# A change to a kernel

A Trainium2 kernel in raw Bass. Each change is traced through the code before it is run; then its result is given, and at the end why.

## The inputs

From the reference program:

~~~python
kernel_name = 'mk_recurrent_d1_jaxref_r8_22ec8c'
~~~

The reference program's inputs, by name, type and shape:

~~~text
L0_attn_x: float32 [4, 1024, 128]
L0_attn_Wqkv: float32 [384, 128]
L0_attn_Wout: float32 [128, 128]
L0_ffn_wqkv: float32 [2, 128, 1536]
L0_ffn_q_scale: float32 [2, 64]
L0_ffn_k_scale: float32 [2, 64]
L0_ffn_wo: float32 [2, 512, 128]
L0_ffn_ln_g: float32 [2, 128]
L0_ffn_ln_b: float32 [2, 128]
L0_ffn_w1: float32 [2, 128, 682]
L0_ffn_b1: float32 [2, 682]
L0_ffn_w2: float32 [2, 341, 128]
L0_ffn_b2: float32 [2, 128]
~~~

## The kernel

This version passes the check below. Parts that the changes do not touch are left out, as marked.

~~~python
from contextlib import ExitStack
import numpy as np
import concourse.bass as bass
from concourse import mybir
from concourse.alu_op_type import AluOpType as ALU
ACT = mybir.ActivationFunctionType
AX_X = mybir.AxisListType.X
F32 = mybir.dt.float32
F32R = mybir.dt.float32r
BF16 = mybir.dt.bfloat16
I32 = mybir.dt.int32
P = 128
BATCH, SEQ, DIM = 4, 1024, 128
TOKENS = BATCH * SEQ
TILES = TOKENS // P
TPB = SEQ // P
CHUNK = 512
CHUNKS = TOKENS // CHUNK
CPB = SEQ // CHUNK
ROW = SEQ + 1
DEPTH = 2
HEADS, HD, WIN = 8, 64, 64
INNER = HEADS * HD
HID = int(DIM * 4 * 2 / 3)
PARTS = [(c, min(P, HID - c)) for c in range(0, HID, P)]
NPART = len(PARTS)
AH, AHD, ABLK = 16, 8, 32
GROUPS, INGRP = 4, 4
BLKS = P // ABLK
VW = AHD + 1
NEG = -1e30
EPS = 1e-5
MAGIC = float(0x5F3759DF)
def live(n, k, count):
    return not isinstance(n, int) or 0 <= n + k < count
def wait(eng, sem, value):
    if not isinstance(value, int) or value > 0:
        eng.wait_ge(sem, value)
def steps(eng, first, start, stop, last, step):
    for n in range(first, start):
        step(n, n % 2)
    with eng.Fori(0, (stop - start) // 2) as it:
        for u in range(2):
            step(it * 2 + (start + u), (start + u) % 2)
    for n in range(stop, last + 1):
        step(n, n % 2)
def pairs(eng, count, body):
    body(0)
    with eng.Fori(1, count) as it:
        body(it)
def build(nc, a, out):
    with ExitStack() as ctx:
        def sb(name, shape, dt=F32):
            return ctx.enter_context(nc.sbuf_tensor(name, shape, dt))
        def sem(name):
            return ctx.enter_context(nc.semaphore(name))
        X = sb("X", [P, TOKENS])
        XS = [sb(f"XS{i}", [P, BATCH * ROW]) for i in range(2)]
        D = sb("D", [P, TOKENS])
        A_OUT = sb("A_OUT", [P, TOKENS])
# ... lines 61 to 63 left out
        mean_w = sb("mean_w", [P, P])
        mean_c = sb("mean_c", [P, 1])
# ... lines 66 to 85 left out
        split = sb("split", [P, 2, 2, CHUNK], F32R)
        sq = sb("sq", [P, 2, CHUNK])
        rstd = sb("rstd", [P, TILES])
        newt = sb("newt", [P, 2, TILES])
        tA = sb("tA", [P, CHUNK])
# ... lines 91 to 98 left out
        V = sb("V", [P, 2, INNER])
        VB = sb("VB", [P, 2, INNER])
# ... lines 101 to 122 left out
        ps = ctx.enter_context(nc.psum_tensor("ps", [P, 8, CHUNK], F32))
# ... lines 124 to 141 left out
        ln_mean = sem("ln_mean")
        ln_centred = sem("ln_centred")
        ln_squared = sem("ln_squared")
        ln_var = sem("ln_var")
        ln_rstd = sem("ln_rstd")
        ln_diag = sem("ln_diag")
        ln_bcast = sem("ln_bcast")
        ln_scaled = sem("ln_scaled")
        xs_dma = sem("xs_dma")
        ffn_hi = sem("ffn_hi")
        ffn_lo = sem("ffn_lo")
        ffn_g = sem("ffn_g")
        ffn_a = sem("ffn_a")
        ffn_gelu = sem("ffn_gelu")
        ffn_hid = sem("ffn_hid")
        ffn_y = sem("ffn_y")
# ... lines 158 to 199 left out
        l_exp = sem("l_exp")
        l_rinv = sem("l_rinv")
        l_prob = sem("l_prob")
        l_pT = sem("l_pT")
        l_pTe = sem("l_pTe")
        l_o = sem("l_o")
        l_oe = sem("l_oe")
        l_y = sem("l_y")
        gate_x = sem("gate_x")
        gate_silu = sem("gate_silu")
        gate_mul = sem("gate_mul")
        gate_out = sem("gate_out")
        stored = sem("stored")
        block = ctx.enter_context(nc.Block())
        def x_before_local(L):
            return CHUNKS + L * (TILES + CHUNKS)
        def x_before_ffn(L):
            return x_before_local(L) + TILES
        N_CONST = 9
        N_FFN = 3 + NPART
        NEWTON = 12
        def xs_before_local(L):
            return 32 * (CHUNKS + L * (TILES + CHUNKS))
        def xs_before_ffn(L):
            return xs_before_local(L) + 32 * TILES
        SPLITS_BEFORE_L = [L * TILES for L in range(DEPTH)]
        def shifted(xs, j, width):
            per = SEQ // width
            return xs[:, bass.ds((j // per) * ROW + (j % per) * width, width)]
        def part(t, j, width):
            return t[:, bass.ds(j * width, width)]
        def hd(ap):
            return ap.rearrange("p (h d) -> p h d", h=HEADS)
        @block.sync
        def _(sp):
            for j in range(CHUNKS):
                sp.dma_start(part(D, j, CHUNK), part(a["xT"], j, CHUNK)).then_inc(lnx_in, 16)
            loads = [(ident[:], a["ident"]), (raw[:, 0:4 * P], a["awt"][:, 0:4 * P]), (mask_in, a["masks"]),
                     (hmask[:], a["hmask"]), (pmask[:], a["pmask"]), (arot[:], a["arot"]),
                     (awv[:], a["awt"][:, 4 * P:5 * P]), (awo[:], a["awo"]), (ltab[:], a["ltab"])]
            for dst, src in loads:
                sp.dma_start(dst, src).then_inc(const_in, 16)
            def load_attn(L):
                sp.dma_start(raw[:], a["wqkv"][L]).then_inc(attn_in, 16)
                sp.dma_start(scales[:], a["scales"][L]).then_inc(attn_in, 16)
            def load_wo(L):
                sp.dma_start(wo[:], a["wo"][L].rearrange("(c p) n -> p c n", p=P)).then_inc(wo_in, 16)
            def load_ffn(L):
                sp.dma_start(raw1[:], a["w1"][L]).then_inc(ffn_in, 16)
                for c, (u, n) in enumerate(PARTS):
                    sp.dma_start(w2[0:n, c, :], a["w2"][L, u:u + n, :]).then_inc(ffn_in, 16)
                sp.dma_start(vecs[:], a["vecs"][L]).then_inc(ffn_in, 16)
                sp.dma_start(b1[:], a["b1"][L]).then_inc(ffn_in, 16)
            def held(value):
                return value if isinstance(value, int) else sp.snap(value)
            def copy_shifted(xs, j, width, done):
                per = SEQ // width
                col, src, done = held((j // per) * ROW + (j % per) * width), held(j * width), held(done)
                late = held(col + 1)
                sp.wait_ge(x_new, done)
                sp.dma_start(xs[0:64, bass.ds(col, width)], X[0:64, bass.ds(src, width)]).then_inc(xs_dma, 16)
                sp.dma_start(xs[64:P, bass.ds(late, width)], X[64:P, bass.ds(src, width)]).then_inc(xs_dma, 16)
            load_wo(0)
            load_ffn(0)
# ... lines 264 to 298 left out
            for half in range(2):
                sp.dma_start(part(x_in, half, TOKENS // 2), part(a["xT"], half, TOKENS // 2)).then_inc(gate_x, 16)
            with sp.Fori(0, CHUNKS) as j:
                col, made = held(j * CHUNK), held(j + 1)
                sp.wait_ge(gate_out, made)
                sp.dma_start(out[:, bass.ds(col, CHUNK)], x_in[:, bass.ds(col, CHUNK)]).then_inc(stored, 16)
            sp.wait_ge(k_prev[0], 16 * (TILES * DEPTH // 2 + 1))
            sp.wait_ge(v_prev[0], 32 * TILES * DEPTH // 2 + 16)
            sp.wait_ge(stored, 16 * CHUNKS)
        @block.tensor
        def _(pe):
            def mm(o, l, r, start=True, stop=True):
                return nc.tensor.matmul(o, l, r, start=start, stop=stop, skip_group_check=True)
            def mm3(o, l_hi, l_lo, r_hi, r_lo):
                mm(o, l_hi, r_hi, True, False)
                mm(o, l_hi, r_lo, False, False)
                return mm(o, l_lo, r_hi, False, True)
            def turn(o, i):
                return nc.tensor.matmul(o, i, ident[:], is_transpose=True, start=True, stop=True,
                                        skip_group_check=True)
            def norm_stats(r, src):
                base = r * CHUNKS
                def step(j, par):
                    if live(j, 0, CHUNKS):
                        wait(pe, ln_centred, (base + j - 1) if not isinstance(j, int) or j > 1 else 0)
                        mm(ps[:, par, :], mean_w[:], src(j)).then_inc(ln_mean, 1)
                    if live(j, -1, CHUNKS):
                        pe.wait_ge(ln_squared, base + j)
                        for k in range(4):
                            last = mm(ps[:, 2, bass.ds((j - 1) * 4 + k, 1)], sq[:, 1 - par, k * P:(k + 1) * P], mean_c[:])
                        last.then_inc(ln_var, 1)
                steps(pe, 0, 2, CHUNKS, CHUNKS, step)
            def norm_bcast(n, par, base, bank):
                pe.wait_ge(ln_diag, base + n + 1)
                mm(ps[:, bank, :], ones[:], diag[:, par, :]).then_inc(ln_bcast, 1)
            pe.wait_ge(const_made, 1)
            pe.wait_ge(lnx_in, 16 * CHUNKS)
            norm_stats(0, lambda j: part(D, j, CHUNK))
            def a_project(j, par):
                if live(j, 0, CHUNKS):
                    pe.wait_ge(a_split, j + 1)
                    for c in range(4):
                        wait(pe, a_tab, 4 * j + c - 3)
                        mm3(ps[:, c, :], awt[:, 0, c * P:(c + 1) * P], awt[:, 1, c * P:(c + 1) * P],
                            split[:, par, 0, :], split[:, par, 1, :]).then_inc(a_qk_mm, 1)
                if live(j, 2, CHUNKS):
                    wait(pe, x_new, j + 1)
                    norm_bcast(j + 2, par, 0, 4 + par)
# ... lines 347 to 350 left out
            def a_tile(n, par):
# ... lines 352 to 379 left out
                if live(n, -1, TILES):
                    pe.wait_ge(a_oTe, n)
                    mm(ps[:, 7, 0:P], awo[:], oAT[:, nxt, :]).then_inc(a_s, 1)
                if live(n, 0, TILES):
                    pe.wait_ge(a_pTe, n + 1)
# ... lines 385 to 393 left out
            for L in range(DEPTH):
# ... lines 395 to 399 left out
                def project(c, hi, lo, made):
                    mm3(ps[:, c, :], hi, lo, wqkv[:, 0, c * INNER:(c + 1) * INNER],
                        wqkv[:, 1, c * INNER:(c + 1) * INNER]).then_inc(made, 1)
                def transposed(n, par, src, ready):
                    pe.wait_ge(ready, base + n + 1)
                    for c in range(4):
                        last = turn(ps[:, 3, c * P:(c + 1) * P], src[:, par, c * P:(c + 1) * P])
                    last.then_inc(l_tr, 1)
                def local(n, par):
# ... lines 409 to 414 left out
                    if live(n, 0, TILES):
                        wait(pe, x_new, (x_before_local(L) + n - 2) if not isinstance(n, int) or n > 2 else 0)
                        transposed(n, par, qr, l_qn)
                    def scores(grp):
# ... lines 419 to 432 left out
                    def turned_probs(grp):
                        if live(n, -1, TILES):
                            pe.wait_ge(l_prob, 2 * (base + n - 1) + grp + 1)
                            wait(pe, l_pTe, 2 * (base + n - 1) + grp)
                            for s in range(4):
                                last = turn(ps[:, 6, s * P:(s + 1) * P], prob[:, nxt, grp, s * P:(s + 1) * P])
                            last.then_inc(l_pT, 1)
# ... lines 440 to 461 left out
                    if live(n, -1, TILES):
# ... lines 463 to 467 left out
                        for s in range(4):
                            for w in range(2):
                                for grp in range(2):
                                    h = 2 * s + grp
                                    vv = (V if w else VB)[:, nxt, h * HD:(h + 1) * HD]
                                    last = mm(ps[64 * grp:64 * grp + 64, 7, s * P + 64 * w:s * P + 64 * w + 64],
                                              vv, pT[:, grp, s * P + 64 * w:s * P + 64 * w + 64])
                        last.then_inc(l_o, 1)
                def live_mask(n):
                    if isinstance(n, int):
                        return min(n % TPB, 1)
                    k = n % TPB
                    return ((k + TPB - 1) // TPB)
                steps(pe, -2, 2, TILES - 2, TILES + 1, local)
                pe.wait_ge(ffn_in, 16 * N_FFN * (L + 1))
                for c in range(2 * NPART):
                    u, n = PARTS[c % NPART]
                    u += (c // NPART) * HID
                    last = mm(ps[0:n, 7, c:c + 1], raw1[:, u:u + n], vecs[:, 1:2])
                last.then_inc(bias_mm, 1)
                pe.wait_ge(xs_dma, xs_before_ffn(L))
                norm_stats(1 + L, lambda j: shifted(XS[1], j, CHUNK))
                pe.wait_ge(w1_made, 1 + L)
                fb = L * CHUNKS
                def ffn(j, par):
                    if live(j, 0, CHUNKS):
                        pe.wait_ge(ffn_lo, fb + j + 1)
                        for c, (u, n) in enumerate(PARTS):
                            for side, off in ((0, HID), (1, 0)):
                                if side == 0:
                                    wait(pe, ffn_gelu, NPART * (fb + j - 1) + c + 1)
                                else:
                                    wait(pe, ffn_hid, NPART * (fb + j - 1) + c + 1)
                                w = slice(off + u, off + u + n)
                                mm3(ps[0:n, 2 + 2 * c + side, :], w1[:, 0, w], w1[:, 1, w], split[:, par, 0, :],
                                    split[:, par, 1, :]).then_inc(ffn_a if side else ffn_g, 1)
                    if live(j, -1, CHUNKS):
                        wait(pe, x_new, (x_before_ffn(L) + j - 1) if not isinstance(j, int) or j > 1 else 0)
                        for c, (u, n) in enumerate(PARTS):
                            pe.wait_ge(ffn_hid, NPART * (fb + j - 1) + c + 1)
                            last = mm(ps[:, 1, :], w2[0:n, c, :], hid[0:n, c, :], c == 0, c == NPART - 1)
                        last.then_inc(ffn_y, 1)
                    if live(j, 2, CHUNKS):
                        wait(pe, ln_scaled, fb + j + 2)
                        norm_bcast(j + 2, par, (1 + L) * CHUNKS, 0)
                steps(pe, -2, 2, CHUNKS - 2, CHUNKS, ffn)
        @block.scalar
        def _(act):
            def norm_stats(r):
                base = r * CHUNKS
                def step(j, par):
                    act.wait_ge(ln_centred, base + j + 1)
                    wait(act, ln_var, base + j - 1)
                    nc.scalar.activation(sq[:, par, :], part(D, j, CHUNK), ACT.Square).then_inc(ln_squared, 1)
                steps(act, 0, 2, CHUNKS, CHUNKS - 1, step)
            norm_stats(0)
            def a_project(j, par):
                act.wait_ge(x_new, j + 1)
                wait(act, a_qk_mm, 4 * (j - 1))
                nc.scalar.activation(split[:, par, 0, :], part(X, j, CHUNK), ACT.Copy).then_inc(a_hi, 1)
            steps(act, 0, 2, CHUNKS, CHUNKS - 1, a_project)
            def a_tile(n, par):
                nxt = 1 - par
                if live(n, 2, TILES):
                    wait(act, a_score, n + 1)
                    wait(act, a_v, n + 1)
                    nc.scalar.activation(qst[:, par, :], part(qA, n + 2, P), ACT.Copy)
                    nc.scalar.activation(xst[:, par].rearrange("p b (r t) -> p b r t", r=INGRP),
                                         part(X, n + 2, P).rearrange("p (b t) -> p b t", b=BLKS).unsqueeze(2)
                                         .broadcast_to([P, BLKS, INGRP, ABLK]), ACT.Copy).then_inc(a_stat, 1)
                if live(n, -1, TILES):
                    act.wait_ge(a_oT, n)
                    nc.scalar.activation(oAT[:, nxt, :], ps[:, 7, 0:P], ACT.Copy).then_inc(a_oTe, 1)
                if live(n, 0, TILES):
                    act.wait_ge(a_pT, n + 1)
                    wait(act, a_o, n - 1)
                    nc.scalar.activation(pT[:, par, :], ps[:, 5, :], ACT.Copy).then_inc(a_pTe, 1)
                if live(n, 1, TILES):
                    act.wait_ge(a_sub, n + 2)
                    nc.scalar.activation(pA[:, nxt, :], pA[:, nxt, :], ACT.Exp,
                                         scale=float(AHD) ** -0.5).then_inc(a_exp, 1)
                if live(n, -1, TILES):
                    act.wait_ge(a_s, n)
                    nc.scalar.activation(part(A_OUT, n - 1, P), ps[:, 7, 0:P], ACT.Copy).then_inc(a_done, 1)
            act.wait_ge(a_rot, 2 * CHUNKS)
            steps(act, -2, 2, TILES - 2, TILES, a_tile)
            for L in range(DEPTH):
                base = L * TILES
                def local(n, par):
                    nxt = 1 - par
                    def square(c):
                        act.wait_ge(l_qk, 2 * (base + n + 2) + c + 1)
                        wait(act, l_norm, base + n + 2)
                        nc.scalar.activation(sq[:, c, :], ps[:, c, :], ACT.Square).then_inc(l_sq, 1)
                    def turned_probs(grp):
                        act.wait_ge(l_pT, 2 * (base + n - 1) + grp + 1)
                        nc.scalar.activation(pT[:, grp, :], ps[:, 6, :], ACT.Copy).then_inc(l_pTe, 1)
                    if live(n, 2, TILES):
                        square(0)
                    if live(n, 0, TILES):
                        act.wait_ge(l_tr, 2 * (base + n) + 1)
                        nc.scalar.activation(qT[:, par, :, :], ps[:, 3, :].rearrange("p (c t) -> p c t", c=4),
                                             ACT.Copy).then_inc(l_tre, 1)
                    if live(n, 0, TILES):
                        act.wait_ge(l_v, base + n + 1)
                        wait(act, l_o, base + n - 1)
                        if live(n, -1, TILES):
                            act.wait_ge(v_prev[nxt], 32 * ((base + n - 1) // 2 + 1))
                        nc.scalar.activation(V[:, par, :], ps[:, 2, :], ACT.Copy).then_inc(l_ve, 1)
                    if live(n, -1, TILES):
                        wait(act, l_o, base + n - 1)
                        turned_probs(0)
                    if live(n, 0, TILES):
                        act.wait_ge(l_tr, 2 * (base + n) + 2)
                        nc.scalar.activation(kT[:, par, :, WIN:WIN + P], ps[:, 3, :].rearrange("p (c t) -> p c t", c=4),
                                             ACT.Copy).then_inc(l_tre, 1)
                    if live(n, 2, TILES):
                        square(1)
                    if live(n, -1, TILES):
                        turned_probs(1)
                    if live(n, -2, TILES):
                        act.wait_ge(l_o, base + n - 1)
                        wait(act, l_y, base + n - 3)
                        nc.scalar.activation(oT[:, par, :], ps[:, 7, :], ACT.Copy).then_inc(l_oe, 1)
                    if live(n, 0, TILES):
                        for grp in range(2):
                            act.wait_ge(l_max, 2 * (base + n) + grp + 1)
                            for s in range(4):
                                nc.scalar.activation(prob[:, par, grp, s * P:(s + 1) * P],
                                                     ps[:, 4 + grp, s * P:(s + 1) * P], ACT.Exp,
                                                     bias=nmax[:, par, grp * 4 + s:grp * 4 + s + 1],
                                                     accum_out=rsum[:, par, grp * 4 + s:grp * 4 + s + 1]).then_inc(l_exp, 1)
                steps(act, -2, 4, TILES - 2, TILES + 1, local)
                norm_stats(1 + L)
                fb = L * CHUNKS
                def ffn(j, par):
                    if live(j, 1, CHUNKS):
                        act.wait_ge(ln_scaled, fb + j + 2)
                        wait(act, ffn_a, NPART * (fb + j))
                        nc.scalar.activation(split[:, 1 - par, 0, :], tA[:], ACT.Copy).then_inc(ffn_hi, 1)
                    if live(j, 0, CHUNKS):
                        for c, (u, n) in enumerate(PARTS):
                            act.wait_ge(ffn_g, NPART * (fb + j) + c + 1)
                            wait(act, ffn_hid, NPART * (fb + j - 1) + c + 1)
                            nc.scalar.activation(gel[c][0:n, :], ps[0:n, 2 + 2 * c, :], ACT.Gelu,
                                                 bias=bias1[0:n, NPART + c:NPART + c + 1]).then_inc(ffn_gelu, 1)
                act.wait_ge(w1_made, 1 + L)
                steps(act, -1, 1, CHUNKS - 1, CHUNKS - 1, ffn)
            def silu(j, par):
                act.wait_ge(x_new, x_before_ffn(DEPTH - 1) + j + 1)
                nc.scalar.activation(part(X, j, CHUNK), part(X, j, CHUNK), ACT.Silu).then_inc(gate_silu, 1)
            steps(act, 0, 0, CHUNKS, CHUNKS - 1, silu)
        @block.vector
        def _(dve):
            v = nc.vector
            def rsqrt(s, t, sem, uses, s_in, low=None):
                links = [0]
                def link(ins):
                    links[0] += 1
                    ins.then_inc(sem, 1)
                    dve.wait_ge(sem, uses * NEWTON + links[0])
                if low is None:
                    link(v.tensor_scalar(s, s_in, EPS, None, ALU.add))
                else:
                    link(v.tensor_scalar(s, s_in, low, None, ALU.max))
                link(v.tensor_scalar(t.bitcast(I32), s.bitcast(I32), 1, None, ALU.logical_shift_right))
                link(v.tensor_scalar(t.bitcast(I32), t.bitcast(I32), -1.0, MAGIC, ALU.mult, ALU.add))
                y, u = t, newt_u(s)
                for k in range(3):
# ... lines 637 to 640 left out
            def newt_u(s):
                return newt[:, 1, 0:s.shape[1]]
            def split_into(slot, src, width, made, value):
                hi, lo = split[:, slot, 0, 0:width], split[:, slot, 1, 0:width]
                v.tensor_copy(hi, src).then_inc(split_hi, 1)
                dve.wait_ge(split_hi, value + 1)
                v.tensor_tensor(lo, src, hi.bitcast(F32), ALU.subtract).then_inc(made, 1)
            def norm_stats(r, src):
                base = r * CHUNKS
                def step(j, par):
                    dve.wait_ge(ln_mean, base + j + 1)
                    v.tensor_tensor(part(D, j, CHUNK), src(j), ps[:, par, :], ALU.subtract).then_inc(ln_centred, 1)
                steps(dve, 0, 0, CHUNKS, CHUNKS - 1, step)
            def norm_rstd(r):
                dve.wait_ge(ln_var, (r + 1) * CHUNKS)
                rsqrt(rstd[:], newt[:, 0, :], ln_rstd, r, ps[:, 2, 0:TILES])
            dve.wait_ge(ones_made, 1)
            v.tensor_scalar(mean_c[:], ones[:, 0:1], 1.0 / DIM, None, ALU.mult)
            v.tensor_scalar(mean_w[:], ones[:], 1.0 / DIM, None, ALU.mult).then_inc(const_made, 1)
            def clear_first(xs):
                for b in range(BATCH):
                    last = v.memset(xs[64:P, b * ROW:b * ROW + 1], 0.0)
                last.then_inc(zeros_made, 1)
# ... lines 664 to 671 left out
            dve.wait_ge(awt_hi, 1)
            v.tensor_tensor(awt[:, 1, :], raw[:, 0:4 * P], awt[:, 0, :].bitcast(F32), ALU.subtract).then_inc(awt_made, 1)
            norm_rstd(0)
            def a_project(j, par):
                nxt = 1 - par
                def rotated(c, t):
                    if live(j, 0, CHUNKS):
                        dve.wait_ge(a_qk_mm, 4 * j + c + 1)
                        wait(dve, a_rot, 2 * j + (c // 2) - 1)
                        v.tensor_tensor(t[:], ps[:, c, :], arot[:, c % 2, bass.ds((j % CPB) * CHUNK, CHUNK)],
                                        ALU.mult).then_inc(a_tab, 1)
                if live(j, 1, CHUNKS):
                    dve.wait_ge(ln_bcast, j + 2)
                    v.tensor_tensor(part(X, j + 1, CHUNK), part(D, j + 1, CHUNK), ps[:, 4 + nxt, :],
                                    ALU.mult).then_inc(x_new, 1)
                rotated(0, tA)
                rotated(1, tB)
                if live(j, 1, CHUNKS):
                    dve.wait_ge(a_hi, j + 2)
                    dve.wait_ge(x_new, j + 2)
                    v.tensor_tensor(split[:, nxt, 1, :], part(X, j + 1, CHUNK), split[:, nxt, 0, :].bitcast(F32),
                                    ALU.subtract).then_inc(a_split, 1)
                rotated(2, kA)
                rotated(3, kB)
            steps(dve, -1, 1, CHUNKS - 1, CHUNKS - 1, a_project)
            def a_tile(n, par):
                nxt = 1 - par
                if live(n, 1, TILES):
# ... lines 700 to 704 left out
                    v.tensor_tensor(pA[:, nxt, :].rearrange("p (g h k) -> p g h k", g=GROUPS, h=INGRP), sc,
                                    amax[:, nxt, :].rearrange("p (g h) -> p g h", g=GROUPS).unsqueeze(3)
                                    .broadcast_to([P, GROUPS, INGRP, ABLK]), ALU.subtract).then_inc(a_sub, 1)
                    dve.wait_ge(a_v, n + 2)
                    wait(dve, a_o, n)
# ... lines 710 to 724 left out
            def attn_weights(L):
                dve.wait_ge(attn_in, 32 * (L + 1))
                v.tensor_copy(wqkv[:, 0, :], raw[:]).then_inc(wqkv_hi, 1)
                for i in range(2):
                    sc = scales[:, i, :].unsqueeze(1).broadcast_to([P, TPB, HD])
                    tab, rot = [t.rearrange("p i (n d) -> p i n d", d=HD) for t in (ltab, lrot)]
                    v.tensor_tensor(rot[:, 2 * i], tab[:, 2 * i], sc, ALU.mult)
                    for half in range(2):
                        d, o = slice(32 * half, 32 * half + 32), slice(32 - 32 * half, 64 - 32 * half)
                        last = v.tensor_tensor(rot[:, 2 * i + 1, :, d], tab[:, 2 * i + 1, :, d], sc[:, :, o], ALU.mult)
                dve.wait_ge(wqkv_hi, 1 + L)
                v.tensor_tensor(wqkv[:, 1, :], raw[:], wqkv[:, 0, :].bitcast(F32), ALU.subtract).then_inc(wqkv_made, 1)
            def ffn_weights(L):
                dve.wait_ge(ffn_in, 16 * N_FFN * (L + 1))
                v.tensor_scalar(w1[:, 0, :], raw1[:], vecs[:, 0:1], None, ALU.mult).then_inc(w1_hi, 1)
                dve.wait_ge(bias_mm, 1 + L)
                n_last = PARTS[-1][1]
                full = lambda t: t.rearrange("p (s c) -> p s c", s=2)[:, :, 0:NPART - 1]
                rest = lambda t: t.rearrange("p (s c) -> p s c", s=2)[0:n_last, :, NPART - 1:NPART]
                v.tensor_tensor(full(bias1[:]), full(ps[:, 7, 0:2 * NPART]), full(b1[:]), ALU.add)
                v.tensor_tensor(rest(bias1[:]), rest(ps[:, 7, 0:2 * NPART]), rest(b1[:]), ALU.add)
                dve.wait_ge(w1_hi, 1 + L)
                v.scalar_tensor_tensor(w1[:, 1, :], raw1[:], vecs[:, 0:1], w1[:, 0, :].bitcast(F32), ALU.mult,
                                       ALU.subtract).then_inc(w1_made, 1)
            attn_weights(0)
            for L in range(DEPTH):
# ... lines 751 to 753 left out
                def link(m, k, slot=0):
# ... lines 755 to 758 left out
                    else:
                        dve.wait_ge(l_newton, (base + m) * NEWTON + k - 1)
                    if k == 2:
                        ins = v.tensor_scalar(y.bitcast(I32), s.bitcast(I32), 1, None, ALU.logical_shift_right)
# ... lines 763 to 770 left out
                    elif k > 3:
                        ins = v.scalar_tensor_tensor(y, u, 1.5, y, ALU.add, ALU.mult)
                    ins.then_inc(l_newton, 1)
                def local(n, par):
                    nxt = 1 - par
                    def links(first, last):
                        if live(n, 2, TILES):
                            for k in range(first, last + 1):
                                link(n + 2, k)
                    def maxima(grp):
                        if live(n, 0, TILES):
                            dve.wait_ge(l_score, 2 * (base + n) + grp + 1)
                            v.tensor_reduce(nmax[:, par, 4 * grp:4 * grp + 4],
                                            ps[:, 4 + grp, :].rearrange("p (s k) -> p s k", s=4),
                                            AX_X, ALU.max, negate=True).then_inc(l_max, 1)
                    if live(n, 1, TILES):
                        wait(dve, l_km, base + n + 1)
                        dve.wait_ge(l_newton, (base + n + 2) * NEWTON)
                        v.tensor_tensor(hd(kn[:]), hd(ps[:, 1, :]),
                                        ss[:, nxt, 8:16].unsqueeze(2).broadcast_to([P, HEADS, HD]),
                                        ALU.mult).then_inc(l_kn, 1)
                        wait(dve, l_tr, 2 * (base + n) - 1)
                        dve.wait_ge(l_qm, base + n + 2)
                        v.tensor_tensor(qr[:, nxt, :], tA[:], tB[:], ALU.add).then_inc(l_qr, 1)
                    if live(n, -1, TILES):
                        dve.wait_ge(l_exp, 8 * (base + n))
                        v.reciprocal(rinv[:, nxt, 4:8], rsum[:, nxt, 4:8]).then_inc(l_rinv, 1)
                    if live(n, 2, TILES):
# ... lines 799 to 806 left out
                        dve.wait_ge(l_sq, 2 * (base + n + 2) + 2)
                        v.tensor_reduce(nt[:, 1, 8:16], hd(sq[:, 1, :]), AX_X, ALU.add).then_inc(l_norm, 1)
                    links(1, 1)
                    maxima(0)
# ... lines 811 to 817 left out
                    if live(n, -2, TILES):
                        dve.wait_ge(l_y, base + n - 1)
                        x = part(X, n - 2, P)
                        v.tensor_tensor(x, x, ps[:, 3, 0:P], ALU.add).then_inc(x_new, 1)
                    links(7, 8)
                    links(9, 9)
                    if live(n, 0, TILES):
                        dve.wait_ge(l_exp, 8 * (base + n) + 4)
                        v.reciprocal(rinv[:, par, 0:4], rsum[:, par, 0:4]).then_inc(l_rinv, 1)
                    links(10, 11)
                    if live(n, 2, TILES):
                        wait(dve, l_qn, base + n + 1)
                        wait(dve, l_kn, base + n + 1)
                        link(n + 2, NEWTON, par)
                def row8(tab, pos, off, width):
                    return lrot[:, tab, bass.ds(pos + off, width)].unsqueeze(1).broadcast_to([P, HEADS, width])
                steps(dve, -3, 2, TILES - 4, TILES + 1, local)
                ffn_weights(L)
                if L + 1 < DEPTH:
                    attn_weights(L + 1)
                dve.wait_ge(w1_made, 1 + L)
                norm_stats(1 + L, lambda j: shifted(XS[1], j, CHUNK))
                norm_rstd(1 + L)
                fb, nb = L * CHUNKS, (1 + L) * CHUNKS
                def ffn(j, par):
                    nxt = 1 - par
                    if live(j, 1, CHUNKS):
                        dve.wait_ge(ln_bcast, nb + j + 2)
                        wait(dve, ffn_hi, fb + j + 1)
                        wait(dve, ffn_lo, fb + j + 1)
                        v.tensor_tensor(tA[:], part(D, j + 1, CHUNK), ps[:, 0, :], ALU.mult).then_inc(ln_scaled, 1)
                        dve.wait_ge(ln_scaled, fb + j + 2)
                        dve.wait_ge(ffn_hi, fb + j + 2)
                        v.tensor_tensor(split[:, nxt, 1, :], tA[:], split[:, nxt, 0, :].bitcast(F32),
                                        ALU.subtract).then_inc(ffn_lo, 1)
                    if live(j, 0, CHUNKS):
                        wait(dve, ffn_y, fb + j)
                        for c, (u, n) in enumerate(PARTS):
                            dve.wait_ge(ffn_gelu, NPART * (fb + j) + c + 1)
                            dve.wait_ge(ffn_a, NPART * (fb + j) + c + 1)
                            v.scalar_tensor_tensor(hid[0:n, c, :], ps[0:n, 3 + 2 * c, :], bias1[0:n, c:c + 1],
                                                   gel[c][0:n, :], ALU.add, ALU.mult).then_inc(ffn_hid, 1)
                    if live(j, -1, CHUNKS):
                        dve.wait_ge(ffn_y, fb + j)
                        x = part(X, j - 1, CHUNK)
                        v.scalar_tensor_tensor(x, ps[:, 1, :], vecs[:, 2:3], x, ALU.add, ALU.add).then_inc(x_new, 1)
                steps(dve, -1, 1, CHUNKS - 1, CHUNKS, ffn)
            dve.wait_ge(gate_x, 32)
            def gate(j, par):
                if live(j, 0, CHUNKS):
                    dve.wait_ge(gate_silu, j + 1)
                    g = part(A_OUT, j, CHUNK)
                    v.tensor_tensor(g, g, part(X, j, CHUNK), ALU.mult).then_inc(gate_mul, 1)
                if live(j, -1, CHUNKS):
                    dve.wait_ge(gate_mul, j)
                    x = part(x_in, j - 1, CHUNK)
                    v.tensor_tensor(x, x, part(A_OUT, j - 1, CHUNK), ALU.add).then_inc(gate_out, 1)
            steps(dve, 0, 2, CHUNKS, CHUNKS, gate)
        @block.gpsimd
        def _(pool):
            g = nc.gpsimd
            g.memset(ones[:], 1.0).then_inc(ones_made, 1)
            g.memset(V[:, 1, :], 0.0)
            g.memset(kT[:, 1, :, P:P + WIN], 0.0).then_inc(windows_zero, 1)
            pool.wait_ge(const_in, 16 * N_CONST)
            for s in range(2):
                last = g.tensor_copy(vexp[:, s, :].rearrange("p (b h c) -> p b h c", h=INGRP, c=VW)[:, :, :, AHD],
                                     pmask[:].unsqueeze(1).broadcast_to([P, BLKS * GROUPS, INGRP]))
            last.then_inc(vones_made, 1)
            def norm_diag(j, slot, used):
                wait(pool, ln_bcast, used)
                g.tensor_tensor(diag[:, slot, :].rearrange("p (k t) -> p k t", k=4),
                                ident[:].unsqueeze(1).broadcast_to([P, 4, P]),
                                rstd[:, bass.ds(j * 4, 4)].unsqueeze(2).broadcast_to([P, 4, P]),
                                ALU.mult).then_inc(ln_diag, 1)
            pool.wait_ge(ln_rstd, NEWTON)
            def a_project(j, par):
                if live(j, 2, CHUNKS):
                    norm_diag(j + 2, par, j + 1)
                if live(j, 0, CHUNKS):
                    for i, (dst, s, t) in enumerate(((qA, tA, tB), (kR, kA, kB))):
                        pool.wait_ge(a_tab, 4 * j + 2 * i + 2)
                        g.tensor_tensor(part(dst, j, CHUNK), s[:], t[:], ALU.add).then_inc(a_rot, 1)
            steps(pool, -2, 0, CHUNKS - 2, CHUNKS - 1, a_project)
            pool.wait_ge(a_rot, 2 * CHUNKS)
            def a_tile(n, par):
                if live(n, 0, TILES):
                    wait(pool, a_score, n - 1)
                    g.tensor_tensor(kexp[:, par, :].rearrange("p (b h k) -> p b h k", b=BLKS, h=INGRP),
                                    part(kR, n, P).rearrange("p (b k) -> p b k", b=BLKS).unsqueeze(2)
                                    .broadcast_to([P, BLKS, INGRP, ABLK]),
                                    hmask[:].unsqueeze(1).unsqueeze(3).broadcast_to([P, BLKS, INGRP, ABLK]),
                                    ALU.mult).then_inc(a_kexp, 1)
            steps(pool, 0, 2, TILES, TILES - 1, a_tile)
            for L in range(DEPTH):
                base = L * TILES
                def row8(tab, pos, off, width):
                    return lrot[:, tab, bass.ds(pos + off, width)].unsqueeze(1).broadcast_to([P, HEADS, width])
                def normalise(m, slot, grp):
                    pool.wait_ge(l_rinv, 2 * (base + m) + grp + 1)
                    p4 = prob[:, slot, grp, :].rearrange("p (s k) -> p s k", s=4)
                    g.tensor_tensor(p4, p4, rinv[:, slot, 4 * grp:4 * grp + 4].unsqueeze(2).broadcast_to([P, 4, P]),
                                    ALU.mult).then_inc(l_prob, 1)
                def local(n, par):
                    nxt = 1 - par
                    if live(n, -1, TILES):
                        normalise(n - 1, nxt, 1)
                    if live(n, 1, TILES):
                        pos = ((n + 1) % TPB) * HD
                        pool.wait_ge(l_qr, base + n + 2)
                        g.tensor_tensor(hd(qr[:, nxt, :]), hd(qr[:, nxt, :]),
                                        ss[:, nxt, 0:8].unsqueeze(2).broadcast_to([P, HEADS, HD]),
                                        ALU.mult).then_inc(l_qn, 1)
                        pool.wait_ge(l_kn, base + n + 2)
                        wait(pool, l_kr, base + n + 1)
                        g.tensor_tensor(hd(kA[:]), hd(kn[:]), row8(2, pos, 0, HD), ALU.mult)
                        g.tensor_tensor(hd(kB[:])[:, :, 0:32], hd(kn[:])[:, :, 32:64], row8(3, pos, 0, 32), ALU.mult)
                        g.tensor_tensor(hd(kB[:])[:, :, 32:64], hd(kn[:])[:, :, 0:32], row8(3, pos, 32, 32),
                                        ALU.mult).then_inc(l_km, 1)
                        pool.wait_ge(l_km, base + n + 2)
                        wait(pool, l_tr, 2 * (base + n))
                        g.tensor_tensor(kr[:, nxt, :], kA[:], kB[:], ALU.add).then_inc(l_kr, 1)
                    if live(n, 0, TILES):
                        normalise(n, par, 0)
                steps(pool, -1, 2, TILES - 2, TILES, local)
                pool.wait_ge(ln_rstd, NEWTON * (2 + L))
                def ffn_norm(j, par):
                    norm_diag(j, par, (1 + L) * CHUNKS + j - 1)
                steps(pool, 0, 0, CHUNKS, CHUNKS - 1, ffn_norm)
def shape_constants():
    f = np.float32
    c = {}
    c["ident"] = np.eye(P, dtype=f)
    i = np.arange(P) % WIN
    k = np.arange(2 * WIN)
    ok = np.where(k[None] < WIN, k[None] >= i[:, None], k[None] - WIN <= i[:, None])
    first = ok & ~((np.arange(P)[:, None] < WIN) & (k[None] < WIN))
    local = [np.tile(np.where(m, 0, NEG), (1, 4)) for m in (first, ok)]
    i, k = np.arange(P) % ABLK, np.arange(ABLK)
    c["masks"] = np.concatenate(local + [np.tile(np.where(k[None] <= i[:, None], 0, NEG), (1, INGRP))], 1).astype(f)
    p = np.arange(P)
    c["hmask"] = (p[:, None] // AHD % INGRP == np.arange(INGRP)[None]).astype(f)
    c["pmask"] = (p[:, None] // ABLK == np.arange(INGRP)[None]).astype(f)
    inv = (f(1.0) / f(10000.0) ** (np.arange(0, AHD, 2, dtype=f) / f(AHD))).astype(f)
    t = (np.arange(SEQ, dtype=f)[None] * inv[p % (AHD // 2)][:, None]).astype(f)
    sign = np.where(p % AHD < AHD // 2, -1, 1).astype(f)[:, None]
    c["arot"] = np.stack([np.cos(t), np.sin(t) * sign], 1).astype(f)
    half = np.arange(0, HD, 2, dtype=f)
    inv = (f(1.0) / f(10000.0) ** (half / f(HD))).astype(f)
    t = np.arange(SEQ, dtype=f)
    fr = (t[:, None] * inv[None]).astype(f)
    b = ((half + f(0.4 * HD)) / f(1.4 * HD)).astype(f)
    power = ((t - SEQ // 2) / f(WIN // 2)).astype(f)
    sc = (b[None] ** power[:, None]).astype(f)
    two = lambda x: np.concatenate([x, x], -1)
    cos, sin, sc = two(np.cos(fr)), np.concatenate([-np.sin(fr), np.sin(fr)], -1), two(sc)
    tabs = np.stack([cos * sc * 8, sin * sc * 8, cos / sc, sin / sc]).astype(f)
    c["ltab"] = np.ascontiguousarray(tabs.reshape(4, TPB, P, HD).transpose(2, 0, 1, 3).reshape(P, 4, TPB * HD))
    return c
def kernel(L0_attn_x, L0_attn_Wqkv, L0_attn_Wout, L0_ffn_wqkv, L0_ffn_q_scale, L0_ffn_k_scale, L0_ffn_wo,
# ... lines 978 to 1000 left out
    ins = {n: nc.dram_tensor(f"in_{n}", x.shape, mybir.dt.from_np(x.dtype), kind="ExternalInput").ap()
           for n, x in arrays.items()}
    out = nc.dram_tensor("out_T", (DIM, TOKENS), F32, kind="ExternalOutput").ap()
# ... lines 1004 to 1007 left out
~~~

## The check

Each version is built for the chip and then run in the instruction-level simulator with its race detector on. The run must end, and the outputs must be finite and agree with the reference within bounds. A version can fail by a data race, a semaphore race, a deadlock, NaN or inf, wrong values, a read of memory that it has not written, or a refusal by the build. The simulator fills memory that was never written with NaN and refuses most reads of bytes that still belong to an earlier tile.

## Change 1, to the kernel above

~~~diff
--- before.py
+++ after.py
@@ -218,6 +218,8 @@
         N_CONST = 9
         N_FFN = 3 + NPART
         NEWTON = 12
+        def rstd_before(L, j):
+            return NEWTON * (1 + L * CHUNKS + j)
         def xs_before_local(L):
             return 32 * (CHUNKS + L * (TILES + CHUNKS))
         def xs_before_ffn(L):
@@ -486,13 +488,12 @@
                     last = mm(ps[0:n, 7, c:c + 1], raw1[:, u:u + n], vecs[:, 1:2])
                 last.then_inc(bias_mm, 1)
                 pe.wait_ge(xs_dma, xs_before_ffn(L))
-                norm_stats(1 + L, lambda j: shifted(XS[1], j, CHUNK))
                 pe.wait_ge(w1_made, 1 + L)
-                fb = L * CHUNKS
+                fb, nb = L * CHUNKS, (1 + L) * CHUNKS
                 def ffn(j, par):
-                    if live(j, 0, CHUNKS):
-                        pe.wait_ge(ffn_lo, fb + j + 1)
-                        for c, (u, n) in enumerate(PARTS):
+                    def up(c):
+                        if live(j, 0, CHUNKS):
+                            u, n = PARTS[c]
                             for side, off in ((0, HID), (1, 0)):
                                 if side == 0:
                                     wait(pe, ffn_gelu, NPART * (fb + j - 1) + c + 1)
@@ -501,16 +502,32 @@
                                 w = slice(off + u, off + u + n)
                                 mm3(ps[0:n, 2 + 2 * c + side, :], w1[:, 0, w], w1[:, 1, w], split[:, par, 0, :],
                                     split[:, par, 1, :]).then_inc(ffn_a if side else ffn_g, 1)
+                    if live(j, 3, CHUNKS):
+                        wait(pe, ln_scaled, fb + j + 2)
+                        if live(j, 2, CHUNKS):
+                            pe.wait_ge(ln_rstd, rstd_before(L, j + 2) + 1)
+                        mm(ps[:, 0, :], mean_w[:], shifted(XS[1], j + 3, CHUNK)).then_inc(ln_mean, 1)
+                    if live(j, 0, CHUNKS):
+                        pe.wait_ge(ffn_lo, fb + j + 1)
+                    up(0)
+                    up(1)
+                    if live(j, 3, CHUNKS):
+                        pe.wait_ge(ln_squared, nb + j + 4)
+                        for k in range(4):
+                            last = mm(ps[:, 0, k:k + 1], sq[:, 1 - par, k * P:(k + 1) * P], mean_c[:])
+                        last.then_inc(ln_var, 1)
+                    up(2)
+                    if live(j, 2, CHUNKS):
+                        if live(j, 3, CHUNKS):
+                            pe.wait_ge(ln_rstd, rstd_before(L, j + 3) + 1)
+                        norm_bcast(j + 2, par, nb, 0)
                     if live(j, -1, CHUNKS):
                         wait(pe, x_new, (x_before_ffn(L) + j - 1) if not isinstance(j, int) or j > 1 else 0)
                         for c, (u, n) in enumerate(PARTS):
                             pe.wait_ge(ffn_hid, NPART * (fb + j - 1) + c + 1)
                             last = mm(ps[:, 1, :], w2[0:n, c, :], hid[0:n, c, :], c == 0, c == NPART - 1)
                         last.then_inc(ffn_y, 1)
-                    if live(j, 2, CHUNKS):
-                        wait(pe, ln_scaled, fb + j + 2)
-                        norm_bcast(j + 2, par, (1 + L) * CHUNKS, 0)
-                steps(pe, -2, 2, CHUNKS - 2, CHUNKS, ffn)
+                steps(pe, -3, 3, CHUNKS - 3, CHUNKS, ffn)
         @block.scalar
         def _(act):
             def norm_stats(r):
@@ -598,21 +615,24 @@
                                                      bias=nmax[:, par, grp * 4 + s:grp * 4 + s + 1],
                                                      accum_out=rsum[:, par, grp * 4 + s:grp * 4 + s + 1]).then_inc(l_exp, 1)
                 steps(act, -2, 4, TILES - 2, TILES + 1, local)
-                norm_stats(1 + L)
-                fb = L * CHUNKS
+                fb, nb = L * CHUNKS, (1 + L) * CHUNKS
                 def ffn(j, par):
-                    if live(j, 1, CHUNKS):
-                        act.wait_ge(ln_scaled, fb + j + 2)
-                        wait(act, ffn_a, NPART * (fb + j))
-                        nc.scalar.activation(split[:, 1 - par, 0, :], tA[:], ACT.Copy).then_inc(ffn_hi, 1)
+                    if live(j, 3, CHUNKS):
+                        act.wait_ge(ln_centred, nb + j + 4)
+                        act.wait_ge(ln_var, nb + j + 2)
+                        nc.scalar.activation(sq[:, 1 - par, :], part(D, j + 3, CHUNK), ACT.Square).then_inc(ln_squared, 1)
                     if live(j, 0, CHUNKS):
                         for c, (u, n) in enumerate(PARTS):
                             act.wait_ge(ffn_g, NPART * (fb + j) + c + 1)
                             wait(act, ffn_hid, NPART * (fb + j - 1) + c + 1)
                             nc.scalar.activation(gel[c][0:n, :], ps[0:n, 2 + 2 * c, :], ACT.Gelu,
                                                  bias=bias1[0:n, NPART + c:NPART + c + 1]).then_inc(ffn_gelu, 1)
+                    if live(j, 2, CHUNKS):
+                        act.wait_ge(ln_scaled, fb + j + 3)
+                        wait(act, ffn_a, NPART * (fb + j + 1))
+                        nc.scalar.activation(split[:, par, 0, :], tA[:], ACT.Copy).then_inc(ffn_hi, 1)
                 act.wait_ge(w1_made, 1 + L)
-                steps(act, -1, 1, CHUNKS - 1, CHUNKS - 1, ffn)
+                steps(act, -3, 1, CHUNKS - 3, CHUNKS - 1, ffn)
             def silu(j, par):
                 act.wait_ge(x_new, x_before_ffn(DEPTH - 1) + j + 1)
                 nc.scalar.activation(part(X, j, CHUNK), part(X, j, CHUNK), ACT.Silu).then_inc(gate_silu, 1)
@@ -836,32 +856,62 @@
                 if L + 1 < DEPTH:
                     attn_weights(L + 1)
                 dve.wait_ge(w1_made, 1 + L)
-                norm_stats(1 + L, lambda j: shifted(XS[1], j, CHUNK))
-                norm_rstd(1 + L)
                 fb, nb = L * CHUNKS, (1 + L) * CHUNKS
                 def ffn(j, par):
-                    nxt = 1 - par
-                    if live(j, 1, CHUNKS):
-                        dve.wait_ge(ln_bcast, nb + j + 2)
-                        wait(dve, ffn_hi, fb + j + 1)
-                        wait(dve, ffn_lo, fb + j + 1)
-                        v.tensor_tensor(tA[:], part(D, j + 1, CHUNK), ps[:, 0, :], ALU.mult).then_inc(ln_scaled, 1)
-                        dve.wait_ge(ln_scaled, fb + j + 2)
-                        dve.wait_ge(ffn_hi, fb + j + 2)
-                        v.tensor_tensor(split[:, nxt, 1, :], tA[:], split[:, nxt, 0, :].bitcast(F32),
-                                        ALU.subtract).then_inc(ffn_lo, 1)
-                    if live(j, 0, CHUNKS):
-                        wait(dve, ffn_y, fb + j)
-                        for c, (u, n) in enumerate(PARTS):
-                            dve.wait_ge(ffn_gelu, NPART * (fb + j) + c + 1)
-                            dve.wait_ge(ffn_a, NPART * (fb + j) + c + 1)
+                    def hidden(c):
+                        if live(j, -1, CHUNKS):
+                            u, n = PARTS[c]
+                            dve.wait_ge(ffn_gelu, NPART * (fb + j - 1) + c + 1)
+                            dve.wait_ge(ffn_a, NPART * (fb + j - 1) + c + 1)
                             v.scalar_tensor_tensor(hid[0:n, c, :], ps[0:n, 3 + 2 * c, :], bias1[0:n, c:c + 1],
                                                    gel[c][0:n, :], ALU.add, ALU.mult).then_inc(ffn_hid, 1)
-                    if live(j, -1, CHUNKS):
-                        dve.wait_ge(ffn_y, fb + j)
-                        x = part(X, j - 1, CHUNK)
+                    def links(first, last):
+                        if live(j, 3, CHUNKS):
+                            y, s, u = newt[:, 0, 0:4], newt[:, 0, 4:8], newt[:, 1, 0:4]
+                            for k in range(first, last + 1):
+                                if k == 1:
+                                    dve.wait_ge(ln_var, nb + j + 4)
+                                dve.wait_ge(ln_rstd, rstd_before(L, j + 3) + k - 1)
+                                if k == 1:
+                                    ins = v.tensor_scalar(s, ps[:, 0, 0:4], EPS, None, ALU.add)
+                                elif k == 2:
+                                    ins = v.tensor_scalar(y.bitcast(I32), s.bitcast(I32), 1, None, ALU.logical_shift_right)
+                                elif k == 3:
+                                    ins = v.tensor_scalar(y.bitcast(I32), y.bitcast(I32), -1.0, MAGIC, ALU.mult, ALU.add)
+                                elif k % 3 == 1:
+                                    ins = v.tensor_tensor(u, s, y, ALU.mult)
+                                elif k % 3 == 2:
+                                    ins = v.scalar_tensor_tensor(u, u, -0.5, y, ALU.mult, ALU.mult)
+                                else:
+                                    to = rstd[:, bass.ds((j + 3) * 4, 4)] if k == NEWTON else y
+                                    ins = v.scalar_tensor_tensor(to, u, 1.5, y, ALU.add, ALU.mult)
+                                ins.then_inc(ln_rstd, 1)
+                    wait(dve, ffn_y, (fb + j - 1) if live(j, -1, CHUNKS) else 0)
+                    hidden(0)
+                    if live(j, 3, CHUNKS):
+                        dve.wait_ge(ln_mean, nb + j + 4)
+                        v.tensor_tensor(part(D, j + 3, CHUNK), shifted(XS[1], j + 3, CHUNK), ps[:, 0, :],
+                                        ALU.subtract).then_inc(ln_centred, 1)
+                    hidden(1)
+                    hidden(2)
+                    if live(j, -2, CHUNKS):
+                        dve.wait_ge(ffn_y, fb + j - 1)
+                        x = part(X, j - 2, CHUNK)
                         v.scalar_tensor_tensor(x, ps[:, 1, :], vecs[:, 2:3], x, ALU.add, ALU.add).then_inc(x_new, 1)
-                steps(dve, -1, 1, CHUNKS - 1, CHUNKS, ffn)
+                    links(1, 6)
+                    if live(j, 2, CHUNKS):
+                        dve.wait_ge(ln_bcast, nb + j + 3)
+                        wait(dve, ffn_hi, fb + j + 2)
+                        wait(dve, ffn_lo, fb + j + 2)
+                        v.tensor_tensor(tA[:], part(D, j + 2, CHUNK), ps[:, 0, :], ALU.mult).then_inc(ln_scaled, 1)
+                    links(7, 9)
+                    if live(j, 2, CHUNKS):
+                        dve.wait_ge(ln_scaled, fb + j + 3)
+                        dve.wait_ge(ffn_hi, fb + j + 3)
+                        v.tensor_tensor(split[:, par, 1, :], tA[:], split[:, par, 0, :].bitcast(F32),
+                                        ALU.subtract).then_inc(ffn_lo, 1)
+                    links(10, 12)
+                steps(dve, -3, 3, CHUNKS - 3, CHUNKS + 1, ffn)
             dve.wait_ge(gate_x, 32)
             def gate(j, par):
                 if live(j, 0, CHUNKS):
@@ -940,8 +990,8 @@
                     if live(n, 0, TILES):
                         normalise(n, par, 0)
                 steps(pool, -1, 2, TILES - 2, TILES, local)
-                pool.wait_ge(ln_rstd, NEWTON * (2 + L))
                 def ffn_norm(j, par):
+                    pool.wait_ge(ln_rstd, rstd_before(L, j + 1))
                     norm_diag(j, par, (1 + L) * CHUNKS + j - 1)
                 steps(pool, 0, 0, CHUNKS, CHUNKS - 1, ffn_norm)
 def shape_constants():
~~~

### Trace

1. The diff in order.
 - `rstd_before(L, j)` = 12(1 + 8L + j) is a new count for `ln_rstd`.
 - PE: the separate FFN `norm_stats` goes. Mean (chunk j+3) and variance (j+3) move into `ffn`, which already had the broadcast (j+2), all now in PSUM bank 0. Steps run -3..8, with 3 and 4 in the Fori.
 - ACT: Square of chunk j+3 into `sq[1-par]` comes first, then Gelu of j, then the high split of j+2. Steps run -3..7.
 - DVE: `hidden` of j-1, centring of j+3, residual of j-2, Newton links for j+3 in `newt`/`rstd`, scaling and low split of j+2. Steps run -3..9.
 - Pool: one whole-layer `ln_rstd` wait becomes a per-chunk wait.

2. Counts. `norm_rstd(0)` leaves `ln_rstd` at 12 (`NEWTON`). Chunk 0 of L=0 starts at `rstd_before(0,0)` = 12 and ends at 24; chunk 7 ends at 108. L=1 starts at 12·9 = 108 and ends at 204. These agree. `ln_mean`, `ln_centred`, `ln_squared` and `ln_var` stand at 8 after the first norm, and nb = 8 for L=0, 16 for L=1, so `nb + j + 4` means chunk j+3 finished. Only DVE increments `ln_rstd`, so no other increment can satisfy its waits.

3. Loop bounds, since `live` returns True for a symbolic index. PE and DVE Fori covers j=3,4: j+3 is at most 7 and j-2 at least 1. ACT Fori covers 1..4, again j+3 at most 7, and it has no negative offset. Parity of the unrolled copies is `(start + u) % 2`, right for 3 and for 1. No out-of-range chunk is issued.

4. Can start-up deadlock, L=0? j=-3: PE skips the `ln_scaled` wait (-1), writes mean 0, then waits `ln_squared` 9. DVE waits `ln_mean` 9 and centres chunk 0; ACT waits `ln_centred` 9 and `ln_var` 7, and squares; PE writes variance; DVE runs links 1-12 to 24.
 j=-2: PE waits `ln_rstd` 13, which link 1 gave. Mean 1, centre, square and variance 1 follow. PE then waits `ln_rstd` 25, link 1 of chunk 1, which precedes DVE's `ln_bcast` wait. Pool made diag 0 at 24. Broadcast 0 lets DVE scale; ACT's high split and DVE's low split follow. It advances.

5. Middle trip j=3, L=0. PE mean 6 waits `ln_scaled` 5 (chunk 4) and `ln_rstd` 73 (link 1 of chunk 5), both from DVE step 2. DVE `hidden(0)` of chunk 2 needs Gelu 7 and `ffn_a` 7, from step 2, then centres 6. PE `up(0)` waits `ffn_hid` 7, just made; `up(1)` waits 8, made after centring. ACT squares 6 before any Gelu of chunk 3, so `ln_squared` 15 does not depend on `up(2)`. PE variance 6, then `up(2)` waits `ffn_hid` 9, which DVE reaches without the variance.
 DVE's residual waits `ffn_y` 2, given by PE step 2. Links 1-6 then release PE's `ln_rstd` 85. Broadcast 5 waits `ln_diag` 14, which pool makes once `ln_rstd` is 84, reached at DVE step 2. PE's y of chunk 2 waits `x_new` at x_before_ffn+2, supplied by residual chunk 1 in the current DVE step. Low split waits for ACT's high split, which waits `ffn_a` 12, already issued by `up(2)`. No cycle appears.

6. Does bank 0 survive three uses per step? Mean is read by centring; variance overwrites it after `ln_squared`, which follows `ln_centred`. Link 1 reads columns 0-3 and increments `ln_rstd`; broadcast waits for that link. Scaling reads it, and the next mean waits `ln_scaled`. The variance matmuls each use start=True and do not accumulate, so clearing the bank's written bits, as the Trainium skill's PSUM page describes, costs nothing.

7. At j=5 `live(j, 3)` is false, so both the `ln_scaled` wait and the extra `ln_rstd` wait vanish. Can broadcast 7 then collide with DVE reading broadcast 6? Broadcast 7 waits `ln_diag` for chunk 7. That diag waits all twelve links of chunk 7, and DVE issues links 10-12 at step 4 after `dve.wait_ge(ln_scaled, fb + j + 3)`, which is scaling of chunk 6 finished. The chain DVE, pool, PE closes it. `up` at step 5 also waits `ffn_hid` from DVE step 5.

8. Slots. `sq[1-par]` is rewritten after `ln_var` nb+j+2, variance of chunk j+1, the same slot's previous reader. `split[:, par]` for j+2 replaces chunk j after `ffn_a` 3(fb+j+1), all of chunk j. `tA` is rewritten after `ffn_hi` and `ffn_lo` of j+1. `hid` of j-1 waits `ffn_y` fb+j-1, y of j-2. Bank 1 for y of j-1 waits the residual of j-2. `gel` waits its `ffn_hid`. Diag slot reuse waits the broadcast two chunks earlier.

9. Newton: s, y and u occupy disjoint four-column ranges of `newt`. Link 4 makes s·y, link 5 makes -0.5·s·y², link 6 makes y(1.5+u); 7-12 repeat, and link 12 writes `rstd` columns 4(j+3). Every link waits for its predecessor's completion count, so the same-engine stale-read hazard of the Trainium skill's VectorE page does not open, also not from link 12 to the next chunk's link 1. PSUM has one tensor input at most in each changed DVE instruction, and GpSimd gets none.

10. The removed norm blocks' orderings. DVE reads `XS[1]` only after `ln_mean`, and PE waited `xs_before_ffn` first. D is written before its scaling, ordered through square, variance, rstd, diag and broadcast. The SP copies during the FFN are partly left out; the printed lines show norm input in `XS[1]`, but not the FFN copies' destination, so no fault can be based on it.

11. Tail. PE step 8 runs y of chunk 7 after DVE step 8 `hidden(7)`, whose Gelu is ACT step 7. DVE step 9 skips the first `ffn_y` wait because 8 is not live, and the residual waits `ffn_y` fb+8. `x_new` still gains eight per layer from `ffn`, so `silu` and the later layer see their old counts. The next layer's projection waits are partly left out.

12. Nothing survives as a fault. The riskiest access is the unguarded-looking broadcast 7 into bank 0 at j=5, closed by `ln_diag` through links 10-12 after `dve.wait_ge(ln_scaled, fb + j + 3)`. The arithmetic is the same per chunk, so a pass is expected; residual doubt lies in the left-out SP and local lines.

Verdict before the run: it passes the check (chance of passing: 88 in 100).

### Result

The version passed the check.

## Why change 1 passed

A near version failed with a data race:

~~~text
PsumBankConflict: PSUM bank conflict (core 0): DVE READ(ps) and the earlier PE WRITE(ps) both use PSUM bank 0, partitions 0-31, and nothing orders them: the earlier instruction is PE instruction #3644 and engine DVE is only synchronized with PE instructions through #3643.
Prior Instruction I-1694 :  PE Matmult out=[dt.float32@ps_set:[[4096, 128], [1, 512]]] in=[dt.float32@XS1_set+512:[[4100, 128], [1, 512]], dt.float32@mean_w_set:[[128, 128], [1, 128]]] start_tensor_calc=True stop_tensor_calc=True tile_size=(128, 128) tile_position=(0, 0)  update:S[ln_mean]++1
[cut]
~~~

From that version to this one:

~~~diff
--- before.py
+++ after.py
@@ -505,4 +505,6 @@
                     if live(j, 3, CHUNKS):
                         wait(pe, ln_scaled, fb + j + 2)
+                        if live(j, 2, CHUNKS):
+                            pe.wait_ge(ln_rstd, rstd_before(L, j + 2) + 1)
                         mm(ps[:, 0, :], mean_w[:], shifted(XS[1], j + 3, CHUNK)).then_inc(ln_mean, 1)
                     if live(j, 0, CHUNKS):
~~~

Bank 0 holds mean, variance columns and broadcast in turn. The easiest break is step j=-2: PE writes the mean of chunk 1 while DVE link 1 still has to read chunk 0's variance, `ps[:, 0, 0:4]`. No broadcast or scaling of this layer's FFN norm has happened yet, so `wait(pe, ln_scaled, fb + j + 2)` asks for 0 in layer 0, which `wait` skips, and for 8 in layer 1, which is already met. The line that holds is `pe.wait_ge(ln_rstd, rstd_before(L, j + 2) + 1)`: in layer 0 it asks for 13, given by link 1's completion.

The near version lacks exactly that wait. Its message names a PE matmul from `XS1_set+512`, the mean of chunk 1, against a DVE read of bank 0. The DVE instruction is not printed; it is likely link 1 of chunk 0, synchronized only through the variance matmuls before #3644.

In later steps the `ln_scaled` count also covers link 1, because DVE issues `links(1, 6)` before that scaling.

The rule comes from the message: two engines may not use one PSUM bank on the same partitions unordered. The Trainium skill's PSUM page states the same hazard per bank and quadrant. The passing version was not run on a chip.

The trace in hindsight. The forecast was right. Step 4 decided it, though only as a deadlock check: "PE waits `ln_rstd` 13, which link 1 gave" is the wait whose removal produced the near version's conflict. Step 6 left that case out: after j=-3 no broadcast or scaling stands between link 1 and the next mean, so its chain does not cover j=-2. Step 12 therefore named broadcast 7 at j=5 as the riskiest access, which is closed as step 7 says, but the near version broke at j=-2. Steps 10 and 11 rested partly on left-out lines; the pass settles their doubts for the simulator only.

To carry over. When several uses of one PSUM bank are pipelined, check the first trips, where a semaphore count may be 0 or already met, and find for each overwrite the wait that covers the last reader there.
